# A change to a kernel

A Trainium2 kernel in raw Bass. Each change is traced through the code before it is run; then its result is given, and at the end why.

## The inputs

From the reference program:

~~~python
kernel_name = 'mk_sandwich_d2_jaxref_r8_d471f6'
~~~

The reference program's inputs, by name, type and shape:

~~~text
L0_attn_x: float32 [2, 1024, 128]
L0_attn_Wq: float32 [128, 128]
L0_attn_Wk: float32 [128, 128]
L0_attn_Wv: float32 [128, 128]
L0_attn_Wproj: float32 [128, 128]
L0_attn_bproj: float32 [128]
L0_attn_Wpre: float32 [128, 128]
L0_attn_bpre: float32 [128]
L0_attn_pi: float32 [1]
L0_ffn_router_weight: float32 [8, 128]
L0_ffn_ff_pre_act_weight: float32 [8, 512, 128]
L0_ffn_gate_weight: float32 [8, 512, 128]
L0_ffn_ff_post_act_weight: float32 [8, 128, 512]
L1_attn_Wq: float32 [128, 128]
L1_attn_Wk: float32 [32, 128]
L1_attn_Wv: float32 [32, 128]
L1_attn_Wo: float32 [128, 128]
L1_attn_E: float32 [255, 8]
L1_ffn_fc1_A: float32 [32, 128, 64]
L1_ffn_fc1_B: float32 [32, 64, 512]
L1_ffn_fc2_A: float32 [32, 512, 64]
L1_ffn_fc2_B: float32 [32, 64, 128]
L1_ffn_fc1_logits: float32 [32]
L1_ffn_fc2_logits: float32 [32]
~~~

## The kernel

This version passes the check below. Parts that the changes do not touch are left out, as marked.

~~~python
from contextlib import ExitStack, contextmanager
import concourse.bass as bass
from concourse import mybir
from concourse.alu_op_type import AluOpType as ALU
P = 128
B, N, C = 2, 1024, 128
TOK = B * N
NT = TOK // P
QT_N = N // P
H, DH = 16, 8
SPLIT = 3
KR = SPLIT * SPLIT * DH
E, DFF, TOPK = 8, 512, 2
CAP = -(-5 * TOK * TOPK // (4 * E))
FT = DFF // P
CH = 512
NCH = TOK // CH
TC = CH // P
EPS_LN = 1e-5
EPS_MOE = 1.1920929e-07
SLOTS = CAP // P
# ... lines 22 to 27 stand in the diff
FAR = 1e30
F32 = mybir.dt.float32
BF16 = mybir.dt.bfloat16
U32 = mybir.dt.uint32
ACT = mybir.ActivationFunctionType
AX = mybir.AxisListType.X
SCORE_SCALE = DH ** -0.5
class Chain:
    def __init__(self, eng, sem):
        self.eng, self.sem, self.n = eng, sem, 0
    def __call__(self, ins):
        self.n += 1
        ins.then_inc(self.sem, 1)
        self.eng.wait_ge(self.sem, self.n)
class Phase:
    def __init__(self, nc, tag):
        self.nc, self.tag, self.ctx, self.sems = nc, tag, ExitStack(), []
    def sb(self, name, shape, dt=F32):
        return self.ctx.enter_context(self.nc.sbuf_tensor(f"{self.tag}_{name}", shape, dt))
    def pb(self, name, shape, dt=F32):
        return self.ctx.enter_context(self.nc.psum_tensor(f"{self.tag}_{name}", shape, dt))
    def sem(self, name):
        s = self.nc.alloc_semaphore(f"{self.tag}_{name}")
        self.sems.append(s)
        return s
@contextmanager
def phase(nc, tag):
    ph = Phase(nc, tag)
    yield ph
    nc.clear_and_free_semaphores(ph.sems)
    nc.all_engine_barrier()
    ph.ctx.close()
def spread(ap, shape):
    return ap.to_broadcast(shape)
def layer_norm(nc, tag, src, dst=None, add_to=None):
    with phase(nc, tag) as ph:
        normed = ph.sb("normed", [P, NT, C]) if dst is None else dst
        stats, agg = ph.sb("stats", [P, NT, 6]), ph.sb("agg", [P, NT, 2])
        var, rstd = ph.sb("var", [P, NT]), ph.sb("rstd", [P, NT])
        s_var, s_std, s_own = ph.sem("var"), ph.sem("std"), ph.sem("own")
        with nc.Block() as block:
            @block.vector
            def _(dve):
# ... lines 71 to 77 left out
                nc.vector.tensor_scalar(var[:], agg[:, :, 1], EPS_LN, None, ALU.add).then_inc(s_var, 1)
                dve.wait_ge(s_std, 1)
                own(nc.vector.reciprocal(rstd[:], var[:]))
                for t in range(NT):
                    last = nc.vector.tensor_scalar(normed[:, t, :], src[:, t, :], agg[:, t, 0:1], rstd[:, t:t + 1],
                                                   ALU.subtract, ALU.mult)
                own(last)
                if add_to is not None:
                    own(nc.vector.tensor_tensor(add_to[:], add_to[:], normed[:], ALU.add))
            @block.scalar
            def _(act):
                act.wait_ge(s_var, 1)
                nc.scalar.activation(var[:], var[:], ACT.Sqrt).then_inc(s_std, 1)
def split(nc, own, f, parts):
    for i in range(SPLIT):
# ... lines 93 to 99 stand in the diff
    with phase(nc, tag) as ph:
        xT = ph.sb("xT", [P, 2, P])
        f = ph.sb("f", [P, 2, nf])
        parts = ph.sb("parts", [P, 2, SPLIT, nf], BF16)
        Qx = ph.sb("Qx", [P, 2, H, SPLIT, SPLIT, DH], BF16)
        Kx = ph.sb("Kx", [P, 2, nk, SPLIT, SPLIT, DH], BF16)
        psT = ph.pb("psT", [P, 2, 512])
        psQ = ph.pb("psQ", [P, 2, 512])
        psX = ph.pb("psX", [P, 4, 8, P], BF16)
        (s_t, s_xT, s_qkv, s_pm, s_pre, s_v, s_f, s_split, s_qx, s_kx, s_xq, s_xk, s_eq, s_ek, s_own) = (
            ph.sem(n) for n in "t xT qkv pm pre v f split qx kx xq xk eq ek own".split())
        with nc.Block() as block:
            @block.tensor
            def _(pe):
                def rows(n):
                    s = n % 2
                    if n >= 2:
                        pe.wait_ge(s_pre if pre else s_xT, n - 1)
                    nc.tensor.transpose(psT[:, s, 0:P], xn[:, b * QT_N + n, :], idf[:]).then_inc(s_t, 1)
# ... lines 119 to 121 left out
                    nc.tensor.matmul(psQ[:, s, 0:width], xT[:, s, :], w[:], start=True, stop=True).then_inc(s_qkv, 1)
                    if pre:
                        nc.tensor.matmul(psT[:, s, P:2 * P], pre[0][:], xT[:, s, :], start=True, stop=True).then_inc(s_pm, 1)
# ... lines 125 to 144 left out
            def _(act):
                for n in range(QT_N + 1):
                    s = n % 2
                    if n < QT_N:
                        act.wait_ge(s_t, n + 1)
                        nc.scalar.activation(xT[:, s, :], psT[:, s, 0:P], ACT.Copy).then_inc(s_xT, 1)
                        act.wait_ge(s_f, n + 1)
                        nc.scalar.activation(V[:, n, :, 0:DH], psQ[:, s, wide + kw:width].rearrange("p (g d) -> p g d", d=DH),
                                             ACT.Copy).then_inc(s_v, 1)
                        if pre:
                            act.wait_ge(s_pm, n + 1)
                            nc.scalar.activation(pre[2][:, n * P:(n + 1) * P], psT[:, s, P:2 * P], ACT.Silu,
                                                 bias=pre[1][:, 0:1]).then_inc(s_pre, 1)
                    if n:
                        act.wait_ge(s_xq, n)
                        nc.scalar.activation(QT[0:KR, :, (n - 1) * P:n * P], psX[0:KR, 0:2].rearrange("p a h t -> p (a h) t"),
                                             ACT.Copy).then_inc(s_eq, 1)
            @block.vector
            def _(dve):
                own = Chain(dve, s_own)
                for n in range(QT_N + 1):
# ... lines 166 to 172 stand in the diff
                                                            psQ[:, s, wide:wide + kw], efar[:, j, :], ALU.add))
                        nc.vector.tensor_copy(f[:, s, wide:wide + kw], psQ[:, s, wide:wide + kw]).then_inc(s_f, 1)
                        dve.wait_ge(s_f, n + 1)
                        if n >= 2:
                            dve.wait_ge(s_kx, n - 1)
                        split(nc, own, f[:, s, :], parts[:, s])
                        nc.vector.engine_nop().then_inc(s_split, 1)
                        if n >= 2:
                            dve.wait_ge(s_xq, n - 1)
                        for i in range(SPLIT):
                            last = nc.vector.tensor_copy(
                                Qx[:, s, :, i], spread(parts[:, s, i, 0:wide].rearrange("p (h d) -> p h d", d=DH).unsqueeze(2),
                                                       [P, H, SPLIT, DH]))
                        last.then_inc(s_qx, 1)
                    if n:
                        dve.wait_ge(s_xk, n)
                        nc.vector.tensor_copy(
                            KT[0:KR, :, (n - 1) * P:n * P],
                            psX[0:KR, 2:4].rearrange("p a h t -> p (a h) t")[:, 0:nk, :]).then_inc(s_ek, 1)
# ... lines 192 to 206 left out
        s_mm, s_even, s_odd = ph.sem("mm"), ph.sem("even"), ph.sem("odd")
        with nc.Block() as block:
            @block.tensor
            def _(pe):
                for t in range(QT_N):
                    if t >= 2:
                        pe.wait_ge(s_odd if t % 2 else s_even, t // 2)
                    for c in range(N // 512):
                        last = nc.tensor.matmul(ps[:, t % 2, c * 512:(c + 1) * 512], preT[:, t * P:(t + 1) * P],
                                                preT[:, c * 512:(c + 1) * 512], start=True, stop=True)
                    last.then_inc(s_mm, 1)
            @block.scalar
            def _(act):
                for t in range(0, QT_N, 2):
                    act.wait_ge(s_mm, t + 1)
                    nc.scalar.activation(L[:, t, :], ps[:, 0, :], ACT.Copy, scale=negpi[:, 0:1]).then_inc(s_even, 1)
            @block.vector
            def _(dve):
                for t in range(1, QT_N, 2):
                    dve.wait_ge(s_mm, t + 1)
                    nc.vector.tensor_scalar(L[:, t, :], ps[:, 1, :], negpi[:, 0:1], None, ALU.mult).then_inc(s_odd, 1)
def attend(nc, tag, b, QT, KT, gkv, V, A, attn, con, segments, rel=None):
    GS = 4
    RPT = H // gkv
    idf, fold = con["idf"], con["fold"]
    with phase(nc, tag) as ph:
        Z = ph.sb("Z", [P, 2, N])
        Pt = ph.sb("Pt", [P, 2, N])
# ... lines 235 to 237 left out
        rz = ph.sb("rz", [P, GS])
        Vh = ph.sb("Vh", [P, QT_N, 32])
        Os = ph.sb("Os", [P, 2, GS * P])
        psS = ph.pb("psS", [P, N])
        psT = ph.pb("psT", [P, 2, N // 2])
        psO = ph.pb("psO", [P, 2, GS * P])
        psF = ph.pb("psF", [P, GS, P])
        (s_s, s_z, s_sub, s_t, s_exp, s_pv, s_vh, s_os, s_f, s_rz, s_div, s_clear) = (
            ph.sem(n) for n in "s z sub t exp pv vh os f rz div clear".split())
        if rel:
            EBT, scratch = rel
            rows = ph.sb("rows", [P, 4, BAND])
            psE = ph.pb("psE", [P, BAND])
            s_e, s_rows = ph.sem("e"), ph.sem("rows")
            s_wr = [ph.sem(f"wr{i}") for i in range(4)]
            s_bias = [ph.sem(f"bias{i}") for i in range(QT_N)]
        with nc.Block() as block:
            @block.tensor
            def _(pe):
                def scores(h, qt, u):
                    if not (type(u) is int and u == 0):
                        pe.wait_ge(s_z, u)
                    for var, k0, k1 in segments(qt):
                        kh = h if gkv == H else var * gkv + h // RPT
                        last = nc.tensor.matmul(psS[:, k0:k1], QT[0:KR, h, qt * P:(qt + 1) * P], KT[0:KR, kh, k0:k1],
                                                start=True, stop=True)
                    last.then_inc(s_s, 1)
                def relative(h, qt, v):
                    if not (type(v) is int and v == 0):
                        pe.wait_ge(s_rows, v)
                    nc.tensor.matmul(psE[:], QT[0:KR, h, qt * P:(qt + 1) * P], EBT[0:KR, :], start=True, stop=True).then_inc(s_e, 1)
                def values(h, qt, u, first):
# ... lines 270 to 280 left out
                def to_rows(h, g, first=False):
                    pe.wait_ge(s_os, h * 2 + (g + 1))
                    if not first:
                        pe.wait_ge(s_div, h * 2 + g)
                    for t in range(GS):
                        last = nc.tensor.matmul(psF[:, t, 0:DH + 1], Os[:, g, t * P:(t + 1) * P], fold[:], start=True, stop=True)
                    last.then_inc(s_f, 1)
                def head(h, first=False, final=False):
                    for qt in range(QT_N):
                        u = h * QT_N + qt
                        pe.wait_ge(s_sub, u + 1)
                        for half in range(2):
                            if not (first and qt == 0):
                                pe.wait_ge(s_exp, u * 2 + (half - 1))
                            for k in range(4):
                                kt = half * 4 + k
# ... lines 297 to 325 left out
                def copy_out(h, g):
                    dve.wait_ge(s_pv, h * QT_N + (g + 1) * GS)
                    nc.vector.tensor_copy(Os[:, g, :], psO[:, g, :]).then_inc(s_os, 1)
                def divide(h, g):
                    dve.wait_ge(s_f, h * 2 + (g + 1))
                    nc.vector.reciprocal(rz[:], psF[:, :, DH]).then_inc(s_rz, 1)
                    dve.wait_ge(s_rz, h * 2 + (g + 1))
                    nc.vector.tensor_tensor(attn[:, b * QT_N + g * GS:b * QT_N + (g + 1) * GS, bass.ts(h, DH)], psF[:, :, 0:DH],
                                            spread(rz[:].unsqueeze(2), [P, GS, DH]), ALU.mult).then_inc(s_div, 1)
# ... lines 335 to 378 left out
                def gather(v, slot, reuse):
                    if reuse is not None:
                        act.wait_ge(s_wr[slot], reuse)
                    act.wait_ge(s_e, v + 1)
                    nc.scalar.activation(rows[:, slot, :], psE[:], ACT.Copy).then_inc(s_rows, 1)
# ... lines 384 to 401 left out
                    def store(h, qt):
                        sp.wait_ge(s_rows, h * QT_N + (qt + 1))
                        sp.dma_start(scratch[qt], rows[:, qt % 4, :]).then_inc(s_wr[qt % 4], 16)
                    def fetch(h, qt):
                        sp.wait_ge(s_wr[qt % 4], h * 32 + (16 if qt < 4 else 32))
                        lo, hi = max(qt - 1, 0), min(qt + 2, QT_N)
                        src = scratch[qt]
                        skew = bass.AP(src.tensor, src.offset + 255 - P * (qt - lo), [[BAND - 1, P], [1, (hi - lo) * P]])
                        sp.dma_start(A[:, qt, lo * P:hi * P], skew).then_inc(s_bias[qt], 16)
# ... lines 411 to 424 left out
def attend_quads(nc, tag, b, QT, KT, V, L, attn, con):
    QUADS, J, GRP = H // 4, 4, 4
    NTILE = QT_N * J
    W = DH + 1
    idf, fold = con["idf"], con["fold4"]
    with phase(nc, tag) as ph:
        Z = ph.sb("Z", [P, J, N])
        Pt = ph.sb("Pt", [P, 2, J, N])
        m = ph.sb("m", [P, J])
        touch = ph.sb("touch", [P, 3, J])
        Vh = ph.sb("Vh", [P, QT_N, J, 32])
        Os = ph.sb("Os", [P, GRP * P])
        rz = ph.sb("rz", [P, GRP, J])
        psS = ph.pb("psS", [P, 2, N])
        psT = ph.pb("psT", [P, 2, N // 2])
        psO = ph.pb("psO", [P, GRP * P])
        psF = ph.pb("psF", [P, GRP, P])
        (s_s, s_z, s_sub, s_t, s_exp, s_pv, s_vh, s_os, s_f, s_rz, s_div, s_clear) = (
            ph.sem(n) for n in "s z sub t exp pv vh os f rz div clear".split())
        with nc.Block() as block:
            @block.tensor
            def _(pe):
                def scores(hq, i, v):
                    qt, j = i // J, i % J
                    if not (type(v) is int and v < 2):
                        pe.wait_ge(s_z, v - 1)
                    for k0 in (0, 512):
                        last = nc.tensor.matmul(psS[:, j % 2, k0:k0 + 512], QT[0:KR, hq * J + j, qt * P:(qt + 1) * P],
                                                KT[0:KR, hq * J + j, k0:k0 + 512], start=True, stop=True)
                    last.then_inc(s_s, 1)
                def values(hq, qt, part, first):
# ... lines 456 to 468 left out
                def to_rows(hq, o, first=False):
                    pe.wait_ge(s_os, hq * 2 + (o + 1))
                    if not first:
                        pe.wait_ge(s_div, hq * 2 + o)
                    for t in range(GRP):
                        last = nc.tensor.matmul(psF[:, t, 0:J * W], Os[:, t * P:(t + 1) * P], fold[:], start=True, stop=True)
                    last.then_inc(s_f, 1)
                def quad(hq, first=False, final=False):
                    for i in range(NTILE):
# ... lines 478 to 480 left out
                        for half in range(2):
                            if not (first and i == 0):
                                pe.wait_ge(s_exp, u * 2 + (half - 1))
                            for k in range(4):
                                kt = half * 4 + k
# ... lines 486 to 509 left out
            def _(dve):
                def divide(hq, o):
                    dve.wait_ge(s_f, hq * 2 + (o + 1))
                    rows = psF[:, :, 0:J * W].rearrange("p t (j d) -> p t j d", d=W)
# ... lines 514 to 535 left out
            def _(pool):
                nc.gpsimd.memset(Vh[:], 0.0).then_inc(s_clear, 1)
                pool.wait_ge(s_clear, 1)
                def quad(hq, first=False):
                    for i in range(NTILE):
# ... lines 541 to 543 left out
                        nc.gpsimd.tensor_scalar(Z[:, j, :], Z[:, j, :], -1.0, m[:, j:j + 1], ALU.mult, ALU.add).then_inc(s_sub, 1)
                        if i == 4:
                            if not first:
                                pool.wait_ge(s_pv, hq * QT_N)
                                nc.gpsimd.tensor_tensor(touch[:, 1, 0:1], Vh[:, 0, 0, 31:32], Vh[:, 0, 0, 31:32], ALU.add)
                            nc.gpsimd.tensor_copy(Vh[:, :, :, 0:W], V[:, :, bass.ds(hq * J, J), :]).then_inc(s_vh, 1)
# ... lines 550 to 553 left out
            def _(act):
                def copy_out(hq, o, first=False):
                    act.wait_ge(s_pv, hq * QT_N + (o + 1) * GRP)
                    if not first:
                        act.wait_ge(s_f, hq * 2 + o)
                    nc.scalar.activation(Os[:], psO[:], ACT.Copy).then_inc(s_os, 1)
                def quad(hq, first=False):
                    for i in range(NTILE):
                        u = hq * NTILE + i
                        qt, j = i // J, i % J
                        if qt == 5 and j == 0:
                            copy_out(hq, 0, first)
                        if qt == 1 and j == 0 and not first:
                            copy_out(hq - 1, 1)
                        if j == 0 and not (first and qt < 2):
                            act.wait_ge(s_pv, hq * QT_N + (qt - 1))
                        for half in range(2):
                            act.wait_ge(s_t, u * 2 + (half + 1))
                            nc.scalar.activation(Pt[:, qt % 2, j, half * (N // 2):(half + 1) * (N // 2)], psT[:, half, :], ACT.Exp).then_inc(s_exp, 1)
                quad(0, first=True)
# ... lines 574 to 579 stand in the diff
        psT = ph.pb("psT", [P, 2, CH])
        psY = ph.pb("psY", [P, 2, TC, C])
        s_t, s_aT, s_y, s_out, s_own = (ph.sem(n) for n in "t aT y out own".split())
        with nc.Block() as block:
            @block.tensor
            def _(pe):
                for g in range(NCH + 1):
                    if g < NCH:
                        for t in range(TC):
                            last = nc.tensor.transpose(psT[:, g % 2, t * P:(t + 1) * P], attn[:, g * TC + t, :], idf[:])
                        last.then_inc(s_t, 1)
# ... lines 591 to 599 left out
            def _(act):
                for g in range(NCH):
                    act.wait_ge(s_t, g + 1)
                    if g >= 2:
                        act.wait_ge(s_y, g - 1)
                    nc.scalar.activation(aT[:, g % 2, :], psT[:, g % 2, :], ACT.Copy).then_inc(s_aT, 1)
# ... lines 606 to 617 left out
def to_columns(nc, tag, xn, hT, idf, router=None, logits=None):
    with phase(nc, tag) as ph:
        psT = ph.pb("psT", [P, 2, CH])
        psL = ph.pb("psL", [P, NT, E])
        s_t, s_h, s_l, s_done = (ph.sem(n) for n in "t h l done".split())
# ... lines 623 to 637 left out
            def _(act):
                for g in range(NCH):
                    act.wait_ge(s_t, g + 1)
                    nc.scalar.activation(hT[:, g * CH:(g + 1) * CH], psT[:, g % 2, :], ACT.Copy).then_inc(s_h, 1)
            if router is not None:
                @block.vector
                def _(dve):
                    dve.wait_ge(s_l, 1)
                    nc.vector.tensor_copy(logits[:], psL[:]).then_inc(s_done, 1)
def sparse_experts(nc, tag, logits, xr, y, con, wp, wg, wo, W1, W2, primitives, logit_rows, logit_all, xin, ydr, s_init):
    full = [P, NT, E]
    flat = "p t e -> p (t e)"
    with phase(nc, tag) as ph:
# ... lines 651 to 653 left out
        wide = ph.sb("wide", [P, NT, E, HI])
        col, junk = ph.sb("col", [P, TOK]), ph.sb("junk", [P, TOK])
        ok, thr, cnt, hot, lo, unit, step, tmp = (ph.sb(n, [P, 1]) for n in "ok thr cnt hot lo unit step tmp".split())
# ... lines 657 to 660 left out
        left = ph.sb("left", [P, E])
# ... lines 662 to 676 left out
        psO = ph.pb("psO", [P, 1024])
# ... lines 678 to 682 left out
        (s_own, s_exp, s_arg, s_wide, s_col, s_ok, s_n, s_thr, s_cmp, s_pre, s_kept, s_place) = (
            ph.sem(n) for n in "own exp arg wide col ok n thr cmp pre kept place".split())
# ... lines 685 to 688 left out
        s_t, s_h, s_pg, s_sg, s_ye, s_o, s_oe, s_add = (ph.sem(n) for n in "t h pg sg ye o oe add".split())
        rev, jfac, onehot0, blk, sub, ones, sel16 = (con[n] for n in "rev jfac j blk below ones sel16".split())
        idf, dump, slot0, again = con["idf"], con["dump"], con["slot0"], con["again"]
# ... lines 692 to 696 left out
        with nc.Block() as block:
            @block.sync
            def _(sp):
# ... lines 700 to 704 left out
                def rows(e):
# ... lines 706 to 963 left out
def feed_forward(nc, tag, hT, W1, W2, y):
    with phase(nc, tag) as ph:
# ... lines 966 to 968 left out
        s_h, s_g, s_y, s_out = (ph.sem(n) for n in "h g y out".split())
        with nc.Block() as block:
            @block.tensor
            def _(pe):
                for c in range(NCH + 1):
                    if c < NCH:
                        for f in range(FT):
# ... lines 976 to 978 left out
                            nc.tensor.matmul(psH[:, f % 2, :], W1[:, f * P:(f + 1) * P], hT[:, c * CH:(c + 1) * CH],
                                             start=True, stop=True).then_inc(s_h, 1)
# ... lines 981 to 990 left out
            def _(act):
                for c in range(NCH):
                    if c >= 2:
                        act.wait_ge(s_y, c - 1)
                    for f in range(FT):
                        act.wait_ge(s_h, c * FT + f + 1)
                        nc.scalar.activation(g[:, c % 2, f, :], psH[:, f % 2, :], ACT.Gelu_apprx_tanh).then_inc(s_g, 1)
            @block.vector
            def _(dve):
                for c in range(NCH):
                    dve.wait_ge(s_y, c + 1)
                    nc.vector.tensor_copy(y[:, c * TC:(c + 1) * TC, :], psY[:, c % 2]).then_inc(s_out, 1)
def sandwich(nc: bass.Bass, x, wqkv0, wpre, bpre, wproj, bproj, pi, router, moe_pre, moe_gate, moe_post,
             wqkv1, wo1, far, band, a1, b1, a2, b2, logit_rows, logit_all, con_f, out):
    keep = ExitStack()
    sb = lambda name, shape, dt=F32: keep.enter_context(nc.sbuf_tensor(name, shape, dt))
    scratch = nc.dram_tensor("relative_rows", (QT_N, P, BAND), F32, kind="Internal").ap()
    x_rows = x.rearrange("(t p) c -> p t c", p=P)
    out_rows = out.rearrange("(t p) c -> p t c", p=P)
    X, y, hT = sb("X", [P, NT, C]), sb("y", [P, NT, C]), sb("hT", [P, TOK])
    W1, W2 = sb("W1", [P, DFF]), sb("W2", [P, FT, C])
    idf, idb = sb("idf", [P, P]), sb("idb", [P, P], BF16)
    blk, below, ones = sb("blk", [P, P]), sb("below", [P, P], BF16), sb("ones", [P, P], BF16)
# ... lines 1014 to 1020 stand in the diff
    xin = nc.dram_tensor("expert_rows", (E * CAP + P, XC), F32, kind="Internal").ap()
    ydr = nc.dram_tensor("token_sums", (TOK + CAP, C), F32, kind="Internal").ap()
    zp = sb("zp", [P, SLOTS, XC])
    rt = sb("rt", [P, E])
    s_init = nc.alloc_semaphore("init")
    with phase(nc, "load") as ph:
        s_x, s_c, s_id, s_fold = ph.sem("x"), ph.sem("c"), ph.sem("id"), ph.sem("fold")
        with nc.Block() as block:
            @block.sync
            def _(sp):
                sp.dma_start(X[:], x_rows).then_inc(s_x, 16)
                sp.dma_start(cf[:], con_f).then_inc(s_x, 16)
                sp.dma_start(rt[:], router).then_inc(s_x, 16)
                sp.wait_ge(s_x, 48)
            @block.vector
            def _(dve):
                v = nc.vector
                v.memset(fold4[:], 0.0).then_inc(s_fold, 1)
                dve.wait_ge(s_fold, 1)
                dve.wait_ge(s_x, 48)
                for j in range(4):
                    v.tensor_copy(fold4[32 * j:32 * j + 32, j * (DH + 1):(j + 1) * (DH + 1)], con["fold"][32 * j:32 * j + 32, :]).then_inc(s_fold, 1)
                dve.wait_ge(s_fold, 5)
# ... lines 1044 to 1075 left out
    with phase(nc, "a0") as ph:
        xn = ph.sb("xn", [P, NT, C])
# ... lines 1078 to 1080 left out
        with nc.Block() as block:
            @block.sync
            def _(sp):
                for dst, src in ((w, wqkv0), (wp, wpre), (wo, wproj), (bp, bpre), (bo, bproj), (npi, pi)):
                    sp.dma_start(dst[:], src).then_inc(s_in, 16)
                sp.dma_start(xin[0:E * CAP].rearrange("(e p j) c -> p e (j c)", e=E, j=SLOTS),
                             spread(zp[:].rearrange("p j c -> p (j c)").unsqueeze(1), [P, E, SLOTS * XC])).then_inc(s_init, 16)
                sp.dma_start(ydr.rearrange("(a p) c -> p a c", p=P), spread(zp[:, 0:1, 0:C], [P, (TOK + CAP) // P, C])).then_inc(s_init, 16)
                sp.wait_ge(s_in, 96)
            @block.vector
            def _(dve):
                dve.wait_ge(s_in, 96)
                nc.vector.tensor_scalar(npi[:], npi[:], -(C ** -0.5), None, ALU.mult).then_inc(s_pi, 1)
                dve.wait_ge(s_pi, 1)
        layer_norm(nc, "n0", X, dst=xn)
        for b in range(B):
            with phase(nc, f"a0b{b}") as pb_:
                QT, KT = pb_.sb("QT", [P, H, N], BF16), pb_.sb("KT", [P, H, N], BF16)
                V = pb_.sb("V", [P, QT_N, H, DH + 1])
                L = pb_.sb("L", [P, QT_N, N])
                preT = pb_.sb("preT", [P, N])
                s_one = pb_.sem("one")
                with nc.Block() as block:
                    @block.gpsimd
                    def _(pool):
                        nc.gpsimd.memset(V[:, :, :, DH:DH + 1], 1.0).then_inc(s_one, 1)
                        pool.wait_ge(s_one, 1)
# ... lines 1108 to 1112 left out
    with phase(nc, "e") as ph:
        xr = ph.sb("xr", [P, NT, XC])
        xn = xr[:, :, 0:C]
        logits = ph.sb("logits", [P, NT, E])
        s_ids = ph.sem("ids")
        with nc.Block() as block:
            @block.gpsimd
            def _(pool):
                nc.gpsimd.iota(xr[:].bitcast(U32)[:, :, XC - 1], [[P, NT]], base=0, channel_multiplier=1).then_inc(s_ids, 1)
                pool.wait_ge(s_ids, 1)
        layer_norm(nc, "n1", X, dst=xn)
        to_columns(nc, "c1", xn, hT, idf, router=rt, logits=logits)
# ... lines 1125 to 1131 stand in the diff
        ef = ph.sb("ef", [P, 2, GKV * DH])
        eb = ph.sb("eb", [P, BAND // P, DH])
        ebp = ph.sb("ebp", [P, SPLIT, BAND // P, DH], BF16)
        ebx = ph.sb("ebx", [P, BAND // P, SPLIT, SPLIT, DH], BF16)
        EBT = ph.sb("EBT", [P, BAND], BF16)
        with phase(nc, "band") as pw:
            psB = pw.pb("psB", [P, BAND // P, P], BF16)
            s_in, s_own, s_x, s_t = (pw.sem(n) for n in "in own x t".split())
            with nc.Block() as block:
                @block.sync
                def _(sp):
                    for dst, src in ((eb[:], band.rearrange("(t p) d -> p t d", p=P)), (w[:], wqkv1), (wo[:], wo1),
                                     (ef[:], far.rearrange("p (a k) -> p a k", a=2))):
                        sp.dma_start(dst, src).then_inc(s_in, 16)
                    sp.wait_ge(s_in, 64)
                @block.vector
                def _(dve):
                    own = Chain(dve, s_own)
                    dve.wait_ge(s_in, 64)
                    split(nc, own, eb[:], ebp)
                    for j in range(SPLIT):
                        last = nc.vector.tensor_copy(ebx[:, :, :, j], spread(ebp[:, j].unsqueeze(2), [P, BAND // P, SPLIT, DH]))
                    last.then_inc(s_x, 1)
                    dve.wait_ge(s_t, 1)
                    own(nc.vector.tensor_copy(EBT[0:KR, :], psB[0:KR].rearrange("p t k -> p (t k)")))
                @block.tensor
                def _(pe):
                    pe.wait_ge(s_x, 1)
                    for t in range(BAND // P):
# ... lines 1161 to 1191 stand in the diff
        xn = ph.sb("xn", [P, NT, C])
        layer_norm(nc, "n3", X, dst=xn)
        to_columns(nc, "c3", xn, hT, idf)
        feed_forward(nc, "g3", hT, W1, W2, y)
        layer_norm(nc, "m3", y, add_to=X)
    with phase(nc, "store") as ph:
        s_out = ph.sem("out")
        with nc.Block() as block:
            @block.sync
            def _(sp):
                sp.dma_start(out_rows, X[:]).then_inc(s_out, 16)
                sp.wait_ge(s_out, 16)
    keep.close()
def kernel(**inputs):
# ... lines 1206 to 1210 left out
    rel = a["L1_attn_E"]
    last = rel.shape[0] - 1
    band = rel[np.clip(255 - np.arange(BAND), -(last // 2), last // 2) + last // 2]
    groups = a["L1_attn_Wk"].shape[0] // heads
    far = np.concatenate([np.tile(rel[last], groups), np.tile(rel[0], groups)])
# ... lines 1216 to 1228 left out
    ins = {
# ... lines 1230 to 1247 left out
    for name, v in ins.items():
        v = np.ascontiguousarray(v)
        arrays[f"in_{name}"] = v
        args.append(nc.dram_tensor(f"in_{name}", v.shape, mybir.dt.from_np(v.dtype), kind="ExternalInput").ap())
    args.append(nc.dram_tensor("out_x", (TOK, C), F32, kind="ExternalOutput").ap())
# ... lines 1253 to 1255 left out
~~~

## The check

Each version is built for the chip and then run in the instruction-level simulator with its race detector on. The run must end, and the outputs must be finite and agree with the reference within bounds. A version can fail by a data race, a semaphore race, a deadlock, NaN or inf, wrong values, a read of memory that it has not written, or a refusal by the build. The simulator fills memory that was never written with NaN and refuses most reads of bytes that still belong to an earlier tile.

## Change 1, to the kernel above

~~~diff
--- before.py
+++ after.py
@@ -22,6 +22,7 @@
 HALF = CAP // 2
 XC = C + E + 1
 BAND = 512
+GKV = 4
 RANK_ROWS = 32 * 64
 KT_C = RANK_ROWS // P
 HI = 16
@@ -93,7 +94,7 @@
         own(nc.vector.tensor_copy(parts[:, i], f))
         if i < SPLIT - 1:
             own(nc.vector.tensor_tensor(f, f, parts[:, i], ALU.subtract))
-def project(nc, tag, b, xn, w, gkv, QT, KT, V, idf, idb, pre=None, efar=None):
+def project(nc, tag, b, xn, w, gkv, QT, KT, V, idf, idb, pre=None, efar=None, scale=-SCORE_SCALE):
     nvar = 3 if efar is not None else 1
     wide, kw = H * DH, gkv * DH
     nf, nk, width = wide + nvar * kw, nvar * gkv, wide + 2 * kw
@@ -166,7 +167,7 @@
                     s = n % 2
                     if n < QT_N:
                         dve.wait_ge(s_qkv, n + 1)
-                        own(nc.vector.tensor_scalar(f[:, s, 0:wide], psQ[:, s, 0:wide], -SCORE_SCALE, None, ALU.mult))
+                        own(nc.vector.tensor_scalar(f[:, s, 0:wide], psQ[:, s, 0:wide], scale, None, ALU.mult))
                         if efar is not None:
                             for j in range(2):
                                 own(nc.vector.tensor_tensor(f[:, s, wide + (j + 1) * kw:wide + (j + 2) * kw],
@@ -574,6 +575,282 @@
                 with act.Fori(1, QUADS) as hq:
                     quad(hq)
                 copy_out(QUADS - 1, 1)
+def attend_direct(nc, tag, b, QT, KT, V, attn, con, EBT, scratch):
+    GROUPS, J, GRP = (H // 4) * QT_N, 4, 4
+    TILES = GROUPS * J
+    W, BW, KM = DH + 1, 3 * P, KR + SPLIT
+    ZR, AR, PR, RR = 3, 8, 6, 3
+    idf, idb, fold = con["idf"], con["idb"], con["fold4"]
+    lo = lambda qt: max(qt - 1, 0) * P
+    hi = lambda qt: min(qt + 2, QT_N) * P
+    band = lambda qt: [kt for kt in range(QT_N) if lo(qt) <= kt * P < hi(qt)]
+    off = lambda qt: [kt for kt in range(QT_N) if kt not in band(qt)]
+    order = lambda qt: band(qt) + off(qt)
+    unit_item = lambda G, i: G * 13 + i + i // 2 + (1 if i >= 4 else 0)
+    rel_item = lambda G, j: G * 13 + (2, 5, 9, 12)[j]
+    extra_item = lambda G: G * 13 + 6
+    def pieces(qt):
+        found, at = [], 0
+        for var, k0, k1 in ((0, lo(qt), hi(qt)), (1, 0, lo(qt)), (2, hi(qt), N)):
+            while k0 < k1:
+                width = min(k1 - k0, 512 - at % 512)
+                found.append((var, k0, width, at))
+                k0, at = k0 + width, at + width
+        return found
+    with phase(nc, tag) as ph:
+        rows = ph.sb("rows", [P, 4, BAND])
+        A = ph.sb("A", [P, AR, BW])
+        Zb = ph.sb("Zb", [P, ZR, J, BW])
+        mm = ph.sb("mm", [P, AR, 2])
+        m = ph.sb("m", [P, ZR, J])
+        neg = ph.sb("neg", [P, ZR, J])
+        left = ph.sb("left", [P, J])
+        mp = ph.sb("mp", [P, ZR, SPLIT, J], BF16)
+        mr = ph.sb("mr", [P, 2, P], BF16)
+        Pt = ph.sb("Pt", [P, PR, J * P])
+        Vh = ph.sb("Vh", [P, QT_N, GKV, 32])
+        Os = ph.sb("Os", [P, GRP * P])
+        rz = ph.sb("rz", [P, GRP, J])
+        psS = ph.pb("psS", [P, 2, N])
+        psT = ph.pb("psT", [P, RR, J * P])
+        psO = ph.pb("psO", [P, GRP * P])
+        (s_rel, s_rows, s_s, s_h, s_m, s_sub, s_mp, s_mt, s_me, s_u, s_exp, s_pv, s_os, s_f, s_rz, s_div, s_clear, s_vh, s_small) = (
+            ph.sem(n) for n in "rel rows s h m sub mp mt me u exp pv os f rz div clear vh small".split())
+        s_wr = [ph.sem(f"wr{i}") for i in range(4)]
+        s_bias = [ph.sem(f"bias{i}") for i in range(AR)]
+        s_md = [ph.sem("md0"), ph.sem("md1")]
+        s_one = ph.sem("one")
+        with nc.Block() as block:
+            @block.tensor
+            def _(pe):
+                held = {}
+                def take(n, user):
+                    kind, count = held.get(n % RR, ("", 0))
+                    held[n % RR] = user
+                    if kind == "unit":
+                        pe.wait_ge(s_exp, count)
+                    if kind == "rel":
+                        pe.wait_ge(s_rows, count)
+                    if kind == "extra":
+                        G = count
+                        if G + 1 < GROUPS:
+                            pe.wait_ge(s_me, G + 2)
+                        if G % 4 == 1 and G > 4:
+                            pe.wait_ge(s_div, G // 4)
+                    return psT[:, n % RR, :]
+                def relative(G, j):
+                    u, hq, qt = G * J + j, G // QT_N, G % QT_N
+                    out = take(rel_item(G - 3, j), ("rel", u + 1))
+                    nc.tensor.matmul(out, QT[0:KR, hq * J + j, qt * P:(qt + 1) * P], EBT[0:KR, :], start=True, stop=True).then_inc(s_rel, 1)
+                def scores(G, j, part):
+                    u, hq, qt = G * J + j, G // QT_N, G % QT_N
+                    if part == 0 and u >= 2:
+                        pe.wait_ge(s_h, u - 1)
+                    var, k0, width, at = pieces(qt)[part]
+                    ins = nc.tensor.matmul(psS[:, u % 2, at:at + width], QT[0:KR, hq * J + j, qt * P:(qt + 1) * P],
+                                           KT[0:KR, var * GKV + hq, k0:k0 + width], start=True, stop=True)
+                    if part == len(pieces(qt)) - 1:
+                        ins.then_inc(s_s, 1)
+                def unit(G, i, ahead):
+                    hq, qt = G // QT_N, G % QT_N
+                    kt = order(qt)[i]
+                    out = take(unit_item(G, i), ("unit", G * 8 + i + 1))
+                    if kt in band(qt):
+                        if i == 0:
+                            pe.wait_ge(s_sub, (G + 1) * J)
+                        for j in range(J):
+                            last = nc.tensor.transpose(out[:, j * P:(j + 1) * P], Zb[:, G % ZR, j, kt * P - lo(qt):(kt + 1) * P - lo(qt)], idf[:])
+                            if j == J - 1:
+                                last.then_inc(s_u, 1)
+                            if j < len(ahead):
+                                scores(G + 2, i // 2, ahead[j])
+                        return
+                    if kt == off(qt)[0]:
+                        pe.wait_ge(s_md[G % 2], 48 * (G // 2 + 1))
+                    var = 1 if kt * P < lo(qt) else 2
+                    nc.tensor.matmul(out, KT[0:KM, var * GKV + hq, kt * P:(kt + 1) * P],
+                                     QT[0:KM, hq * J:(hq + 1) * J, qt * P:(qt + 1) * P], start=True, stop=True).then_inc(s_u, 1)
+                    for part in ahead:
+                        scores(G + 2, i // 2, part)
+                def values(G, i):
+                    hq, qt = G // QT_N, G % QT_N
+                    q = G * 8 + i
+                    if q == 0:
+                        pe.wait_ge(s_vh, GKV)
+                    if i == 0 and G and G % GRP == 0:
+                        pe.wait_ge(s_os, G // GRP)
+                    pe.wait_ge(s_exp, q + 1)
+                    for j in range(J):
+                        last = nc.tensor.matmul(psO[32 * j:32 * j + 32, (qt % GRP) * P:(qt % GRP + 1) * P], Vh[:, order(qt)[i], hq, :],
+                                                Pt[:, q % PR, j * P:(j + 1) * P], start=i == 0, stop=i == QT_N - 1)
+                    last.then_inc(s_pv, 1)
+                def turn_max(G, out):
+                    pe.wait_ge(s_mp, G + 1)
+                    nc.tensor.transpose(out[0:SPLIT * J, 0:P // 2].bitcast(BF16), mp[:, G % ZR].rearrange("p s j -> p (s j)"), idb[:]).then_inc(s_mt, 1)
+                def to_rows(c, out):
+                    pe.wait_ge(s_os, c + 1)
+                    for t in range(GRP):
+                        last = nc.tensor.matmul(out[:, 256 + t * 64:256 + t * 64 + J * W], Os[:, t * P:(t + 1) * P], fold[:], start=True, stop=True)
+                    last.then_inc(s_f, 1)
+                for G in range(-3, GROUPS):
+                    for i in range(QT_N):
+                        ahead = []
+                        if 0 <= G + 2 < GROUPS:
+                            n = len(pieces((G + 2) % QT_N))
+                            ahead = list(range((n + 1) // 2)) if i % 2 == 0 else list(range((n + 1) // 2, n))
+                        if G >= 0:
+                            unit(G, i, ahead)
+                        else:
+                            for part in ahead:
+                                scores(G + 2, i // 2, part)
+                        if i % 2:
+                            if G + 3 < GROUPS:
+                                relative(G + 3, i // 2)
+                            if i == 1 and G >= 1:
+                                values(G - 1, 6)
+                                values(G - 1, 7)
+                            if i > 1 and G >= 0:
+                                values(G, i - 3)
+                                values(G, i - 2)
+                        if i == 3 and G >= -1:
+                            out = take(extra_item(G), ("extra", G))
+                            if G % 4 == 1 and G > 4:
+                                to_rows(G // 4 - 1, out)
+                            if G + 1 < GROUPS:
+                                turn_max(G + 1, out)
+                values(GROUPS - 1, 6)
+                values(GROUPS - 1, 7)
+                to_rows(GROUPS // GRP - 1, take(extra_item(GROUPS), ("extra", GROUPS)))
+            @block.vector
+            def _(dve):
+                v = nc.vector
+                def tile(G, j):
+                    u, qt = G * J + j, G % QT_N
+                    width = hi(qt) - lo(qt)
+                    dve.wait_ge(s_bias[u % AR], 16 * (u // AR + 1))
+                    if G >= ZR and j == 0:
+                        dve.wait_ge(s_u, (G - ZR) * 8 + len(band((G - ZR) % QT_N)))
+                    dve.wait_ge(s_s, u + 1)
+                    v.reduce_max(mm[:, u % AR, 1:2], psS[:, u % 2, width:N], AX)
+                    v.tensor_tensor_reduce(out=Zb[:, G % ZR, j, 0:width], in0=psS[:, u % 2, 0:width], in1=A[:, u % AR, 0:width], scale=1.0,
+                                           scalar=-3e38, op0=ALU.add, op1=ALU.max, accum_out=mm[:, u % AR, 0:1]).then_inc(s_h, 1)
+                def group_max(G):
+                    dve.wait_ge(s_h, (G + 1) * J)
+                    if G >= ZR:
+                        dve.wait_ge(s_mp, G - ZR + 1)
+                    u = G * J % AR
+                    v.reduce_max(m[:, G % ZR, :], mm[:, u:u + J, :], AX).then_inc(s_m, 1)
+                def max_rows(G):
+                    dve.wait_ge(s_mt, G + 1)
+                    if G >= 2:
+                        dve.wait_ge(s_md[G % 2], 48 * (G // 2))
+                    v.tensor_copy(mr[0:SPLIT * J, G % 2, :], psT[0:SPLIT * J, extra_item(G - 1) % RR, 0:P // 2].bitcast(BF16)).then_inc(s_me, 1)
+                def copy_out(c):
+                    dve.wait_ge(s_pv, (c + 1) * GRP * 8)
+                    if c:
+                        dve.wait_ge(s_f, c)
+                    v.tensor_copy(Os[:], psO[:]).then_inc(s_os, 1)
+                def divide(c, n):
+                    dve.wait_ge(s_f, c + 1)
+                    got = psT[:, n % RR, 256:512].rearrange("p (t k) -> p t k", t=GRP)[:, :, 0:J * W].rearrange("p t (j d) -> p t j d", d=W)
+                    v.reciprocal(rz[:], got[:, :, :, DH]).then_inc(s_rz, 1)
+                    dve.wait_ge(s_rz, c + 1)
+                    hq, o = c // 2, c % 2
+                    out = attn[:, b * QT_N + o * GRP:b * QT_N + (o + 1) * GRP, hq * J * DH:(hq + 1) * J * DH]
+                    v.tensor_tensor(out.rearrange("p t (j d) -> p t j d", d=DH), got[:, :, :, 0:DH],
+                                    spread(rz[:].unsqueeze(3), [P, GRP, J, DH]), ALU.mult).then_inc(s_div, 1)
+                for G in range(-2, GROUPS):
+                    for j in range(J):
+                        if G + 2 < GROUPS:
+                            tile(G + 2, j)
+                            if j == J - 1:
+                                group_max(G + 2)
+                        if j == 0 and G > 0 and G % GRP == 0:
+                            copy_out(G // GRP - 1)
+                        if j == 1:
+                            if G >= -1 and G + 1 < GROUPS:
+                                max_rows(G + 1)
+                            if G % 4 == 1 and G > 4:
+                                divide(G // 4 - 1, extra_item(G))
+                copy_out(GROUPS // GRP - 1)
+                divide(GROUPS // GRP - 1, extra_item(GROUPS))
+            @block.gpsimd
+            def _(pool):
+                g = nc.gpsimd
+                own = Chain(pool, s_small)
+                g.memset(Vh[:], 0.0).then_inc(s_clear, 1)
+                pool.wait_ge(s_clear, 1)
+                for k in range(GKV):
+                    g.tensor_copy(Vh[:, :, k, 0:W], V[:, :, k, :]).then_inc(s_vh, 1)
+                for G in range(GROUPS):
+                    qt, z = G % QT_N, G % ZR
+                    pool.wait_ge(s_m, G + 1)
+                    if G >= ZR:
+                        pool.wait_ge(s_mt, G - ZR + 1)
+                    own(g.tensor_scalar(neg[:, z, :], m[:, z, :], -1.0, None, ALU.mult))
+                    own(g.tensor_copy(mp[:, z, 0, :], neg[:, z, :]))
+                    own(g.tensor_tensor(left[:], neg[:, z, :], mp[:, z, 0, :], ALU.subtract))
+                    own(g.tensor_copy(mp[:, z, 1, :], left[:]))
+                    own(g.tensor_tensor(left[:], left[:], mp[:, z, 1, :], ALU.subtract))
+                    g.tensor_copy(mp[:, z, 2, :], left[:]).then_inc(s_mp, 1)
+                    pool.wait_ge(s_mp, G + 1)
+                    for j in range(J):
+                        zb = Zb[:, z, j, 0:hi(qt) - lo(qt)]
+                        g.tensor_scalar(zb, zb, 1.0, neg[:, z, j:j + 1], ALU.mult, ALU.add).then_inc(s_sub, 1)
+            @block.scalar
+            def _(act):
+                def gather(G, j):
+                    u = G * J + j
+                    act.wait_ge(s_rel, u + 1)
+                    if u >= 4:
+                        act.wait_ge(s_wr[u % 4], 16 * (u // 4))
+                    nc.scalar.activation(rows[:, u % 4, :], psT[:, rel_item(G - 3, j) % RR, :], ACT.Copy).then_inc(s_rows, 1)
+                for G in range(-3, GROUPS):
+                    for i in range(QT_N):
+                        if G >= 0:
+                            q = G * 8 + i
+                            act.wait_ge(s_u, q + 1)
+                            if q >= PR:
+                                act.wait_ge(s_pv, q - PR + 1)
+                            nc.scalar.activation(Pt[:, q % PR, :], psT[:, unit_item(G, i) % RR, :], ACT.Exp).then_inc(s_exp, 1)
+                        if i % 2 and G + 3 < GROUPS:
+                            gather(G + 3, i // 2)
+            @block.sync
+            def _(sp):
+                sp.dma_start(KT[KR:KM, :, :].rearrange("p a n -> p (a n)").rearrange("p (r n) -> p r n", n=P),
+                             spread(con["ones"][0:SPLIT, :].unsqueeze(1), [SPLIT, 3 * GKV * QT_N, P])).then_inc(s_one, 16)
+                sp.wait_ge(s_one, 16)
+                def store(u):
+                    sp.wait_ge(s_rows, u + 1)
+                    if u >= QT_N:
+                        sp.wait_ge(s_bias[u % AR], 16 * (u // AR))
+                    sp.dma_start(scratch[u % QT_N], rows[:, u % 4, :]).then_inc(s_wr[u % 4], 16)
+                def fetch(u):
+                    qt = (u // J) % QT_N
+                    sp.wait_ge(s_wr[u % 4], 16 * (u // 4 + 1))
+                    if u >= AR:
+                        sp.wait_ge(s_h, u - AR + 1)
+                    src = scratch[u % QT_N]
+                    skew = bass.AP(src.tensor, src.offset + 255 - P * (qt - lo(qt) // P), [[BAND - 1, P], [1, hi(qt) - lo(qt)]])
+                    sp.dma_start(A[:, u % AR, 0:hi(qt) - lo(qt)], skew).then_inc(s_bias[u % AR], 16)
+                def max_rows(G):
+                    hq, qt = G // QT_N, G % QT_N
+                    sp.wait_ge(s_me, G + 1)
+                    for s in range(SPLIT):
+                        sp.dma_start(QT[KR + s:KR + s + 1, hq * J:(hq + 1) * J, qt * P:(qt + 1) * P], mr[s * J:(s + 1) * J, G % 2, :]).then_inc(s_md[G % 2], 16)
+                for G in range(-3, GROUPS):
+                    for j in range(J):
+                        u = (G + 3) * J + j
+                        if j == 2 and 0 <= G + 1 < GROUPS:
+                            max_rows(G + 1)
+                        if u < TILES:
+                            store(u)
+                        if 1 <= u < TILES + 1:
+                            fetch(u - 1)
+                for i in range(AR):
+                    sp.wait_ge(s_bias[i], 16 * (TILES // AR))
+                for i in range(2):
+                    sp.wait_ge(s_md[i], 48 * (GROUPS // 2))
 def output_projection(nc, tag, attn, w, y, idf, residual=None, bias=None):
     with phase(nc, tag) as ph:
         aT = ph.sb("aT", [P, 2, CH])
@@ -1014,7 +1291,7 @@
     cf = sb("cf", [P, 3 + E + E + DH + 1])
     place, placei, again = sb("place", [P, 1 + E]), sb("placei", [P, 1 + E], U32), sb("again", [P, E, NT])
     fold4 = sb("fold4", [P, 4 * (DH + 1)])
-    con = {"idf": idf, "fold4": fold4, "blk": blk, "below": below, "ones": ones, "j": cf[:, 0:1], "jfac": cf[:, 1:3],
+    con = {"idf": idf, "idb": idb, "fold4": fold4, "blk": blk, "below": below, "ones": ones, "j": cf[:, 0:1], "jfac": cf[:, 1:3],
            "rev": cf[:, 3:3 + E], "sel16": cf[:, 3 + E:3 + 2 * E],
            "fold": cf[:, 3 + 2 * E:3 + 2 * E + DH + 1],
            "dump": place[:, 0:1], "slot0": place[:, 1:1 + E], "again": again}
@@ -1125,7 +1402,6 @@
         sparse_experts(nc, "x1", logits, xr, y, con, moe_pre, moe_gate, moe_post, W1, W2, (a1, b1, a2, b2), logit_rows, logit_all,
                        xin, ydr, s_init)
         layer_norm(nc, "m1", y, add_to=X)
-    GKV = far.shape[1] // (2 * DH)
     with phase(nc, "a1") as ph:
         xn = hT[:].rearrange("p (t c) -> p t c", c=C)
         w, wo = ph.sb("w", [P, wqkv1.shape[1]]), ph.sb("wo", [P, C])
@@ -1161,31 +1437,18 @@
                         last = nc.tensor.transpose(psB[0:KR, t, :], ebx[:, t].rearrange("p i j d -> p (i j d)"), idb[:])
                     last.then_inc(s_t, 1)
         layer_norm(nc, "n2", X, dst=xn)
-        def segments(qt):
-            cuts = [0, max(qt - 1, 0) * P, min(qt + 2, QT_N) * P, N]
-            found = []
-            for var, k0, k1 in ((1, cuts[0], cuts[1]), (0, cuts[1], cuts[2]), (2, cuts[2], cuts[3])):
-                for a, z in ((k0, min(k1, 512)), (max(k0, 512), k1)):
-                    if a < z:
-                        found.append((var, a, z))
-            return found
         for b in range(B):
             with phase(nc, f"a1b{b}") as pb_:
                 QT, KT = pb_.sb("QT", [P, H, N], BF16), pb_.sb("KT", [P, 3 * GKV, N], BF16)
                 V = pb_.sb("V", [P, QT_N, GKV, DH + 1])
-                A = pb_.sb("A", [P, QT_N, N])
-                s_one, s_zero = pb_.sem("one"), pb_.sem("zero")
+                s_one = pb_.sem("one")
                 with nc.Block() as block:
                     @block.gpsimd
                     def _(pool):
                         nc.gpsimd.memset(V[:, :, :, DH:DH + 1], 1.0).then_inc(s_one, 1)
                         pool.wait_ge(s_one, 1)
-                    @block.vector
-                    def _(dve):
-                        nc.vector.memset(A[:], 0.0).then_inc(s_zero, 1)
-                        dve.wait_ge(s_zero, 1)
-                project(nc, f"p1{b}", b, xn, w, GKV, QT, KT, V, idf, idb, efar=ef)
-                attend(nc, f"t1{b}", b, QT, KT, GKV, V, A, y, con, segments, rel=(EBT, scratch))
+                project(nc, f"p1{b}", b, xn, w, GKV, QT, KT, V, idf, idb, efar=ef, scale=SCORE_SCALE)
+                attend_direct(nc, f"t1{b}", b, QT, KT, V, y, con, EBT, scratch)
         output_projection(nc, "o1", y, wo, y, idf)
         layer_norm(nc, "m2", y, add_to=X)
     with phase(nc, "f") as ph:
~~~

### Trace

1. Hunks in order.
 - `GKV = 4` becomes a module constant; the line deriving it from `far` goes.
 - `project` gains `scale`, used in the Q `tensor_scalar`.
 - `attend_direct` is new: 4 banks of `psS`, 3 of `psT`, 1 of `psO`; new SBUF rings `rows`, `A`, `Zb`, `mm`, `mp`, `mr`, `Pt`; semaphores with per-slot DMA ones.
 - `con` gains `idb`.
 - `segments`, the [P, 8, 1024] `A` and its memset with `s_zero` go; layer 1 calls the new code with `scale=SCORE_SCALE`.

2. Does `GKV = 4` fit? `psX[0:KR, 2:4]` offers 16 slots and `nk = 3*4 = 12` fits; `width = 128+64 = 192`. The defining shape of `far` comes from omitted lines. The old index `kh = var*gkv + h//RPT` with RPT = 4 equals the new `var * GKV + hq`. Nothing printed disagrees.

3. Sign. Scores and `relative` both use QT, so both flip together to positive. `Zb*1 + neg` is score minus max, and Exp follows. For off-band tiles, KT rows 72..74 are ones and QT rows 72..74 hold three bf16 pieces of `neg`, so K = 75 gives the same quantity. Consistent.

4. Space. PSUM: 4+3+1 = 8 banks, exactly full. SBUF new: 8192+12288+18432+12288+4096+2048+512 plus a few hundred bytes, about 58 KB; the old `A`, `Z`, `Pt`, `rows`, `Os`, `Vh` were 32768+8192+8192+8192+4096+1024, about 62 KB. No growth.

5. Ring `psT`, 13 items per group: units at 0,1,3,4,7,8,10,11, rel at 2,5,9,12, extra at 6. PE trip i=1 takes 1 then 2; i=3 takes 4, 5, then 6; i=7 takes 11, 12. The order is sequential, and `held[n % RR]` waits on the prior user's reader: `s_exp` at G*8+i+1, `s_rows` at u+1, `s_me` at G+2. For G=5 the extra also carries `to_rows(0)`, and the next user waits `s_div` ≥ 1, which `divide(0, ...)` supplies. At G=31 the extra writes nothing and imposes no wait. Skipped items leave the previous user in `held`. Bank sharing closes.

6. Inside one extra bank, `to_rows` fills columns 256..483 and `turn_max` columns 0..63 as bf16. Could DVE read the bank while PE writes? `max_rows` waits `s_mt`, and the transpose follows `to_rows` on PE; matmuls complete in program order by the Trainium skill's TensorE page. The transpose's clearing of written-bits touches no data, and nothing there accumulates. Its output is a unit-step run of 128 elements, so every pair is an aligned word. Closed.

7. `psS`: pieces for qt=3 are (0,256,384,0), (1,0,128,384), (1,128,128,512), (2,640,384,640); qt=0 has widths 256, 256, 512. None crosses column 512. Two `start=True` writes share a bank with disjoint columns, and only bits are cleared. Half u%2 is reused after `s_h` ≥ u-1, that is tile u-2 read. The unincremented `reduce_max` precedes the `tensor_tensor_reduce` on strict-FIFO DVE, and that one carries `s_h`. `group_max` waits `s_h` at (G+1)*4 before reading `mm`.

8. `Zb` (3 slots): tile G=3 waits `s_u` ≥ 0*8 + len(band(0)) = 2, so the transposes of both band units of group 0 are over. Pool changes it after `s_m`, PE reads after `s_sub` ≥ (G+1)*4. `m` reuse waits `s_mp` ≥ G-2, `mp` reuse `s_mt` ≥ G-2; both name group G-3. `neg` and `left` stay on Pool and their reads follow `own` waits.

9. DMA rings. `rows[u%4]`: gather u=4 waits `s_wr[0]` ≥ 16, store 0 landed. `scratch[u%8]`: store 8 waits `s_bias[0]` ≥ 16, fetch 0 landed. `A[u%8]`: fetch 8 waits `s_h` ≥ 1. Could two DMAs share a semaphore in flight? Each next one on a slot is issued after a chain that includes the previous full count. For `s_md`, three DMAs make 48; those of group G+2 need `s_me`, whose copy waits 48*((G+2)//2). No mixed counts. The skew reaches column 127-p+383 ≤ 510 for inner qt, and 255-p+255 for qt=0; in range.

10. KT ones. KT[72:75] is written by DMA, [3, 96, 128] on both sides. PE has no direct wait on `s_one`; SP waits `s_one` ≥ 16 before issuing any `max_rows`, and PE's first off unit waits `s_md`. Ordered. QT rows 72..74 are in partitions apart from those read by `QT[0:KR]`, and each column block is written once.

11. Shapes at operands: the QT destination is [1, 4, 128] against `mr` [4, 128], 512 elements in the same order, no partition step in a later dim. Whether the builder wants equal rank is not shown and the Trainium skill does not say. Likewise the off matmul has a [75, 4, 128] moving operand with a flat [128, 512] output, 512 columns and one bank. These are the residual risk, with `tensor_tensor_reduce`, whose operands (PSUM in0, SBUF in1) are legal: one PSUM tensor input.

12. Deadlock at start. PE G=-3 issues `relative(0, j)`; ACT gathers; SP stores and fetches. Fetch 3 comes after store 4, needing `relative(1, 0)` at PE G=-2, i=1, which precedes nothing blocked. DVE tile(0..3) then `group_max(0)`, Pool group 0, `turn_max(0)` at PE G=-1, i=3. SP `max_rows(0)` sits at SP G=-1, j=2; DVE there needs fetches 4 and 5, issued at SP G=-2. Progress holds.

13. Middle trip G=8. `values(8,0)` at i=3 waits `s_os` ≥ 2; DVE `copy_out(1)` comes after tile(10,0), whose scores are at i=0,1, and waits `s_pv` ≥ 64, met by `values(7,7)` at i=1, and `s_f` ≥ 1 from G=5. The rel item 9 at i=5 waits `s_me` ≥ 10; DVE j=1 needs tile(10,1), scored at i=2,3. Exp q waits values q-6: i=4 needs index 6 of G-1, issued at i=1. No cycle.

14. Last trip. Fetch 127 is at SP G=29, j=0; `max_rows(31)` at SP G=30. Final waits: `s_bias` 16*16, `s_md` 48*16, both exact. `copy_out(7)` waits `s_pv` ≥ 256, then `to_rows(7)` into item 422 and `divide(7)`. Nothing waits on the last `s_div`; is its increment unordered with the clear? In the passing L phase `s_even` ends at 4 while PE waits at most for 3, so the block exit must cover compute increments.

15. `psO`: `start=i == 0` clears a quadrant of the bank, after the earlier qt columns finished all eight tiles. Vh's zero columns fill 32 rows, so `Os` holds no unwritten bytes. `con["idb"]` names a tensor already used by `project`.

16. No fault survives. The riskiest access is the QT row write from `mr`, closed for order by `pe.wait_ge(s_md[G % 2], 48 * (G // 2 + 1))`; its rank mismatch is the remaining doubt, a possible refusal by the build. The forecast is a pass.

Verdict before the run: it passes the check (chance of passing: 73 in 100).

### Result

The version passed the check. It also gave the right result on a Trainium2 chip.

## Why change 1 passed

A near version failed with a data race:

~~~text
PsumBankConflict: PSUM bank conflict (core 0): DVE READ(t10_psT) and the earlier PE WRITE(t10_psT) both use PSUM bank 6, partitions 0-31, and nothing orders them: the earlier instruction is PE instruction #6422 and engine DVE is only synchronized with PE instructions through #6418.
Prior Instruction I-12918 :  PE Matmult out=[dt.float32@t10_psT_set+1472:[[1536, 128], [1, 36]]] in=[dt.float32@fold4_set:[[36, 128], [1, 36]], dt.float32@t10_Os_set+384:[[512, 128], [1, 128]]] start_tensor_calc=True stop_tensor_calc=True tile_size=(128, 128) tile_position=(0, 0)  update:S[t10_f]++1
[cut]
~~~

From that version to this one:

~~~diff
--- before.py
+++ after.py
@@ -715,8 +715,8 @@
                         if i == 3 and G >= -1:
                             out = take(extra_item(G), ("extra", G))
+                            if G % 4 == 1 and G > 4:
+                                to_rows(G // 4 - 1, out)
                             if G + 1 < GROUPS:
                                 turn_max(G + 1, out)
-                            if G % 4 == 1 and G > 4:
-                                to_rows(G // 4 - 1, out)
                 values(GROUPS - 1, 6)
                 values(GROUPS - 1, 7)
~~~

The weak spot is the extra bank of `psT`. At G=5, 9, ..., 29 one bank receives both `to_rows` (columns 256 to 483) and `turn_max` (columns 0 to 63). DVE's `max_rows` reads it after `dve.wait_ge(s_mt, G + 1)`, its only wait on a PE increment.

Here `to_rows` is issued first, so the transpose that raises `s_mt` is PE's last write to the bank. Matmuls complete in program order (the Trainium skill's TensorE page), so `s_mt` covers the four fold matmuls too. In the other direction, DVE runs `max_rows(G + 1)` before `divide`, so `divide` also follows the transpose.

The near version issued `turn_max` first. PE was known only through #6418, while the conflicting write was #6422, four later. That fits the transpose followed by four `to_rows` matmuls: the write updates `t10_f`, and offset 1472 = 1024 + 256 + 192 is slot 2, t=3, likely at G=5. The reader is cut from the message, but it must be the `max_rows` copy: DVE otherwise reads `psT` only in `divide`, which waits for `s_f`, the semaphore that this write raises.

The deciding rule, from the message and the PSUM page, is that two engines conflict by bank and 32-partition quadrant, even on disjoint columns. On a chip the near order risks `PSUM_COLLISION`; no chip run of it is shown.

The trace in hindsight. Step 6 decided it: "the transpose follows `to_rows` on PE" is the order that the near version lacked. Step 16 ranked the QT row write as riskier.

The recounts agree: items 0, 1, 3, 4, 7, 8, 10, 11 for units, slot waits 16*16 and 48*16, `s_pv` 256, item 422.

Step 2 rested on left-out lines for the shape of `far`: its `np.concatenate` is printed, but the line that sets `heads`, used in `groups`, is not. Step 14 inferred from the L phase that "the block exit must cover compute increments". Step 11 left open the rank of the QT destination against `mr` and the three-dimensional moving operand. The pass settles these for this build and simulator, and the right result on the chip agrees.

To carry over. When two PE writers share a PSUM bank and 32-partition quadrant and another engine waits on only one of them before it reads, check that the awaited one is issued last or that the later one waits for the read, because disjoint columns do not prevent a bank conflict.
